# A change to a kernel

A Trainium2 kernel in Tile for eight cores. Each change is traced through the code before it is run; then its result is given, and at the end why.

## The inputs

From the reference program:

~~~python
kernel_name = 'mk_vit_tower_d1_tok_img1024_r4_5c4c7e'
~~~

The reference program's inputs, by name, type and shape, before any split over the cores:

~~~text
x: bfloat16 [64, 3, 224, 224]
L0_tok_W: bfloat16 [768, 256]
L0_attn_Wq_down: bfloat16 [256, 1024]
L0_attn_Wk_down: bfloat16 [256, 1024]
L0_attn_Wv_down: bfloat16 [256, 1024]
L0_attn_Wq_up_c: bfloat16 [64, 8]
L0_attn_Wq_up_e: bfloat16 [64, 8]
L0_attn_Wk_up_c: bfloat16 [64, 8]
L0_attn_Wk_up_e: bfloat16 [64, 8]
L0_attn_Wv_up: bfloat16 [64, 16]
L0_attn_Wc: bfloat16 [256, 256]
L0_ffn_w1: bfloat16 [1024, 256]
L0_ffn_b1: bfloat16 [1024]
L0_ffn_w2: bfloat16 [256, 1024]
L0_ffn_b2: bfloat16 [256]
~~~

## The kernel

This version passes the check below.

~~~python
from contextlib import ExitStack
import numpy as np
import ml_dtypes
import concourse.bass as bass
from concourse import mybir
from concourse.replica_groups import get_cc_xor_peer_info
BF = mybir.dt.bfloat16
FH = mybir.dt.float16
F32 = mybir.dt.float32
ACTF = mybir.ActivationFunctionType
ALU = mybir.AluOpType
AX = mybir.AxisListType
T = 196
NI = 8
PAIR = 2 * T
NG = NI // 2
LAG = 7
NTOK = NI * T
TT = 112
EPS = 1e-5
SHIFT = 24.0
M_MAX = 3.0e4
L_HI = float(np.exp(80.0))
L_LO = float(np.exp(-74.0))
def input_shard_spec():
    return {"x": (("core_a", "core_b", "hbm"), None, None, None)}
def _constants():
    bf = ml_dtypes.bfloat16
    ident = np.eye(128, dtype=np.float32)
    q = np.arange(128)[:, None]
    k = np.arange(128)[None, :]
    mask = np.where(k > q, -1e30, 0.0).astype(np.float32)
    mask4 = np.tile(mask, (1, 4))
    sel = np.zeros((128, 4, 128), np.float32)
    for g in range(4):
        for t in range(4):
            sel[32 * g + t, t, :] = -1.0
    gm = np.zeros((128, 128), np.float32)
    for g in range(4):
        b = 32 * g
        for d in range(8):
            gm[b + d, b + d] = 1.0
            for src in (8, 16):
                for dst in (8, 16):
                    gm[b + src + d, b + dst + d] = 1.0
    ones = np.full((128, 128), 1.0 / 256, np.float32)
    cen = np.zeros((128, 2, 256), np.float32)
    for c in range(2):
        for p in range(128):
            cen[p, c, :] = -1.0 / 256
            cen[p, c, c * 128 + p] += 1.0
    gneg = np.zeros((128, 128), np.float32)
    for g in range(4):
        gneg[32 * g : 32 * g + 32, 32 * g + 24] = -0.5
    bfc = np.concatenate([ident, mask4, ones, cen.reshape(128, -1), gneg], axis=1).astype(bf)
    fhc = np.concatenate([sel.reshape(128, -1), gm, ident], axis=1).astype(np.float16)
    inv = 1.0 / 10000.0 ** (np.arange(0, 8, 2, dtype=np.float32) / 8)
    fr = np.arange(T, dtype=np.float32)[:, None] * inv[None, :]
    emb = np.concatenate([fr, fr], axis=-1).T
    slot = np.concatenate([np.ones((8, T)), np.cos(emb), np.sin(emb), np.zeros((8, T))], axis=0)
    row24 = (np.arange(128) % 32 == 24).astype(np.float32)[:, None]
    tab = np.concatenate([np.tile(np.tile(slot, (4, 1)), (1, 2)), row24], axis=1).astype(np.float32)
    return bfc, fhc, tab
def kernel(tc, ins, outs):
    nc = tc.nc
    out = outs[0]
    x = ins["x"]
    bfc_np, fhc_np, tab_np = _constants()
    fhc_d = nc.inline_tensor(fhc_np, name="fhc")
    bfc_d = nc.inline_tensor(bfc_np, name="bfc")
    tab_d = nc.inline_tensor(tab_np, name="ropetab")
    with (
        tc.tile_pool(name="const", bufs=1) as cp,
        tc.tile_pool(name="wk", bufs=2) as wk,
        tc.tile_pool(name="dram", bufs=1, space=bass.MemoryType.DRAM) as dp,
        tc.tile_pool(name="mm", bufs=4, space=bass.MemoryType.PSUM) as mm,
        tc.tile_pool(name="sps", bufs=2, space=bass.MemoryType.PSUM) as sps,
    ):
        su_cm = tc.tile_pool(name="setup", bufs=1)
        su = su_cm.__enter__()
        nc.scalar.preload_act_table_set("natural_log_exp_and_others")
        xs = []
        def load_x(g, engs):
            t = su.tile([96, 14, 224], BF, name="xs", bufs=2)
            for k in range(6):
                engs[k % len(engs)].dma_start(
                    out=t[16 * k : 16 * k + 16],
                    in_=x[2 * g + k // 3, k % 3].rearrange("(py i) w -> i py w", i=16),
                )
            xs.append(t)
        hsc = [dp.tile([96, 3136], BF, name=f"scr{g}") for g in range(NG)]
        xtok = []
        wd = {}
        def permute_x(g):
            xp = su.tile([96, 3136], BF, name="xp", bufs=2)
            xpv = xp[:].rearrange("p (j py px) -> p j py px", j=16, py=14)
            xsv = xs[g][:].rearrange("p py (px j) -> p j py px", j=16)
            if g == 0:
                nc.vector.tensor_copy(xpv[:, :, 0:9], xsv[:, :, 0:9])
                nc.scalar.copy(xpv[:, :, 9:14], xsv[:, :, 9:14])
            else:
                for j in range(0, 16, 8):
                    nc.vector.tensor_copy(xpv[:, j : j + 8], xsv[:, j : j + 8])
            nc.sync.dma_start(out=hsc[g][:], in_=xp[:])
            if g == 0:
                load_wd("v", nc.sync)
            t = su.tile([98, 4, 768], BF, name="xtok", bufs=2)
            nc.sync.dma_start(
                out=t[:], in_=hsc[g][:].rearrange("p f -> (p f)").rearrange("(a p f) -> p a f", a=4, f=768)
            )
            xtok.append(t)
        ET = mybir.EngineType
        order = ExitStack()
        order.enter_context(tc.manual_schedule(engines={ET.PE, ET.Activation, ET.DVE, ET.Pool, ET.SP}))
        load_x(0, (nc.sync, nc.scalar))
        bfc = cp.tile([128, bfc_np.shape[1]], BF, name="bfc")
        nc.scalar.dma_start(out=bfc[:], in_=bfc_d[:])
        ident = bfc[:, 0:128]
        mask4 = bfc[:, 128:640]
        ones = bfc[:, 640:768]
        cen = bfc[:, 768:1280].rearrange("p (c f) -> p c f", c=2)
        gneg = bfc[:, 1280:1408]
        us = su.tile([128, 48], BF, name="us")
        uo = 0
        uoff = {}
        for n in ("q_up_c", "q_up_e", "k_up_c", "k_up_e", "v_up"):
            w = ins[f"L0_attn_W{n}"]
            d = w.shape[1]
            uoff[n] = uo
            nc.gpsimd.dma_start(out=us[:, uo : uo + d], in_=w[:, :].unsqueeze(0).to_broadcast([2, 64, d]))
            uo += d
        def load_wd(n, eng):
            wd[n] = su.tile([128, 2, 1024], BF, name=f"wd{n}")
            eng.dma_start(out=wd[n][:], in_=ins[f"L0_attn_W{n}_down"].rearrange("(k p) h -> p k h", p=128))
        load_wd("q", nc.scalar)
        permute_x(0)
        load_wd("k", nc.scalar)
        wtok = cp.tile([128, 6, 256], BF, name="wtok")
        nc.scalar.dma_start(out=wtok[:], in_=ins["L0_tok_W"].rearrange("(k p) h -> p k h", p=128))
        fhc = cp.tile([128, fhc_np.shape[1]], FH, name="fhc")
        nc.scalar.dma_start(out=fhc[:], in_=fhc_d[:])
        sel = fhc[:, 0:512].rearrange("p (t k) -> p t k", t=4)
        gmat = fhc[:, 512:640]
        identh = fhc[:, 640:768]
        tabt = cp.tile([128, PAIR + 1], F32, name="tab")
        nc.scalar.dma_start(out=tabt[:], in_=tab_d[:])
        tab = tabt[:, 0:PAIR]
        kone = tabt[:, PAIR : PAIR + 1]
        load_x(1, (nc.sync,))
        wc = cp.tile([128, 2, 256], BF, name="wc")
        w1n = su.tile([128, 8, 256], BF, name="w1n")
        w2n = su.tile([128, 2, 1024], BF, name="w2n")
        b1b = cp.tile([128, 8], BF, name="b1b")
        b1 = cp.tile([128, 8], F32, name="b1")
        b2 = cp.tile([128, 256], BF, name="b2")
        def late_loads():
            load_x(2, (nc.sync,))
            permute_x(1)
            load_x(3, (nc.sync,))
            nc.sync.dma_start(out=wc[:], in_=ins["L0_attn_Wc"].rearrange("(k p) h -> p k h", p=128))
            nc.sync.dma_start(out=w1n[:], in_=ins["L0_ffn_w1"].rearrange("(k p) d -> p k d", p=128))
            nc.sync.dma_start(out=w2n[:], in_=ins["L0_ffn_w2"].rearrange("(k p) h -> p k h", p=128))
            with nc.allow_non_contiguous_dma(reason="small bias"):
                nc.sync.dma_start(out=b1b[:], in_=ins["L0_ffn_b1"].rearrange("(k p) -> p k", p=128))
            nc.sync.dma_start(out=b2[:], in_=ins["L0_ffn_b2"].rearrange("(o d) -> o d", o=1).to_broadcast([128, 256]))
        u = {}
        for n in "qk":
            ut = cp.tile([128, 64], BF, name=f"u{n}")
            nc.gpsimd.memset(ut[:], 0.0)
            c0, e0 = uoff[f"{n}_up_c"], uoff[f"{n}_up_e"]
            for hh in range(2):
                rows = slice(64 * hh, 64 * hh + 64)
                o = 32 * hh
                nc.gpsimd.tensor_copy(ut[rows, o : o + 8], us[rows, c0 : c0 + 8])
                nc.gpsimd.tensor_copy(ut[rows, o + 8 : o + 16], us[rows, e0 : e0 + 8])
                e = us[rows, e0 : e0 + 8].rearrange("p (i two) -> p i two", two=2)
                r = ut[rows, o + 16 : o + 24].rearrange("p (i two) -> p i two", two=2)
                nc.gpsimd.tensor_scalar(r[:, :, 0], e[:, :, 1], -1.0, None, ALU.mult)
                nc.gpsimd.tensor_copy(r[:, :, 1], e[:, :, 0])
            u[n] = ut
        ut = cp.tile([128, 32], BF, name="uv")
        nc.gpsimd.memset(ut[:], 0.0)
        for hh in range(2):
            rows = slice(64 * hh, 64 * hh + 64)
            nc.gpsimd.tensor_copy(ut[rows, 16 * hh : 16 * hh + 16], us[rows, uoff["v_up"] : uoff["v_up"] + 16])
        u["v"] = ut
        eps = cp.tile([128, 1], F32, name="eps")
        nc.gpsimd.memset(eps[:], EPS)
        nshift = cp.tile([128, 1], F32, name="nshift")
        nc.gpsimd.memset(nshift[:], -SHIFT)
        onec = cp.tile([128, 1], F32, name="onec")
        nc.gpsimd.memset(onec[:], 1.0)
        vaug = [cp.tile([128, 2, 16, 17], BF, name=f"vaug{i}") for i in range(NI)]
        for i in range(NI):
            nc.gpsimd.memset(vaug[i][:, :, :, 16], 1.0)
        rcall = cp.tile([128, NG, 2, 2, 16], F32, name="rcall")
        nc.gpsimd.memset(rcall[:], 1.0)
        qas = [cp.tile([128, 4, PAIR], FH, name=f"qa{g}") for g in range(NG)]
        kas = [cp.tile([128, 4, PAIR], FH, name=f"ka{g}") for g in range(NG)]
        hts = [cp.tile([128, 2, PAIR], BF, name=f"ht{g}") for g in range(NG)]
        h1t = cp.tile([128, 2, NTOK], BF, name="h1t")
        z2t = cp.tile([128, 2, NTOK], BF, name="z2t")
        wf = {}
        for n, width in (("q", 64), ("k", 64), ("v", 32)):
            wdt = su.tile([128, 8, 256], BF, name="wdt", bufs=2)
            for i in range(2):
                ps = mm.tile([128, 8, 128], BF, name="mmt", tag="mm")
                for j in range(8):
                    nc.tensor.transpose(ps[:, j, :], wd[n][:, i, j * 128 : (j + 1) * 128], ident)
                (nc.scalar.copy if i else nc.vector.tensor_copy)(wdt[:, :, i * 128 : (i + 1) * 128], ps[:])
            wf[n] = cp.tile([128, 2, 8 * width], FH, name=f"wf{n}")
            for i in range(2):
                ps = mm.tile([128, 512], F32, name="mmt", tag="mm")
                for j in range(8):
                    nc.tensor.matmul(
                        ps[:, j * width : (j + 1) * width],
                        wdt[:, j, i * 128 : (i + 1) * 128],
                        u[n][:],
                        start=True,
                        stop=True,
                    )
                nc.scalar.activation(
                    wf[n][:, i, :], ps[:, 0 : 8 * width], ACTF.Copy, scale=0.25 if n == "q" else 1.0
                )
        w1t = cp.tile([128, 2, 1024], BF, name="w1t")
        w2t = cp.tile([128, 8, 256], BF, name="w2t")
        alpha1 = cp.tile([128, 8], F32, name="alpha1")
        alpha2 = cp.tile([128, 2], F32, name="alpha2")
        def binarize():
            nc.gpsimd.tensor_copy(b1[:], b1b[:])
            nc.vector.tensor_reduce(alpha1[:], w1n[:], AX.X, ALU.add, apply_absolute_value=True)
            nc.vector.tensor_scalar(alpha1[:], alpha1[:], 1.0 / 256, None, ALU.mult)
            yield
            nc.vector.tensor_reduce(alpha2[:], w2n[:], AX.X, ALU.add, apply_absolute_value=True)
            nc.vector.tensor_scalar(alpha2[:], alpha2[:], 1.0 / 1024, None, ALU.mult)
            yield
            s1 = su.tile([128, 8, 256], BF, name="s1")
            nc.scalar.activation(s1[:], w1n[:], ACTF.Sign)
            s2 = su.tile([128, 2, 1024], BF, name="s2")
            nc.scalar.activation(s2[:], w2n[:], ACTF.Sign)
            yield
            for i in range(2):
                nc.vector.tensor_scalar(s2[:, i, :], s2[:, i, :], alpha2[:, i : i + 1], None, ALU.mult)
            for i in range(2):
                yield
                ps = mm.tile([128, 8, 128], BF, name="mmt", tag="mm")
                for j in range(8):
                    nc.tensor.transpose(ps[:, j, :], s1[:, j, i * 128 : (i + 1) * 128], ident)
                nc.vector.tensor_copy(w1t[:, i, :], ps[:].rearrange("p j f -> p (j f)"))
                ps = mm.tile([128, 8, 128], BF, name="mmt", tag="mm")
                for j in range(8):
                    nc.tensor.transpose(ps[:, j, :], s2[:, i, j * 128 : (j + 1) * 128], ident)
                nc.vector.tensor_copy(w2t[:, :, i * 128 : (i + 1) * 128], ps[:])
        def layernorm(src, n, zdst):
            hc = []
            sq = wk.tile([128, 2, PAIR], BF, name="sq", bufs=2)
            for m in range(2):
                ps = mm.tile([128, 512], F32, name="mmt", tag="mm")
                for c in range(2):
                    nc.tensor.matmul(
                        ps[:, 0:n], cen[:, c, m * 128 : (m + 1) * 128], src(c), start=(c == 0), stop=(c == 1)
                    )
                nc.scalar.activation(sq[:, m, 0:n], ps[:, 0:n], ACTF.Square)
                hc.append(ps)
            yield
            var = mm.tile([128, 512], F32, name="mmt", tag="mm")
            for m in range(2):
                nc.tensor.matmul(var[:, 0:n], ones, sq[:, m, 0:n], start=(m == 0), stop=(m == 1))
            rstd = wk.tile([128, PAIR], F32, name="rstd", bufs=2)
            nc.scalar.activation(rstd[:, 0:n], var[:, 0:n], ACTF.Ln, bias=eps[:])
            nc.scalar.activation(rstd[:, 0:n], rstd[:, 0:n], ACTF.Exp, scale=-0.5)
            for m in range(2):
                nc.vector.tensor_tensor(zdst[:, m, 0:n], hc[m][:, 0:n], rstd[:, 0:n], op=ALU.mult)
        def front(g):
            qa, ka, ht = qas[g], kas[g], hts[g]
            xt = wk.tile([128, 6, PAIR], BF, name="xt", bufs=1)
            for fp in range(3):
                yield
                ps = mm.tile([128, 2, PAIR], BF, name="mmt", tag="mm")
                for f2 in range(2):
                    f = 2 * fp + f2
                    for a in range(4):
                        nc.tensor.transpose(
                            ps[:, f2, a * 98 : (a + 1) * 98],
                            xtok[g][:, a, f * 128 : (f + 1) * 128],
                            ident[0:98, 0:98],
                        )
                (nc.vector.tensor_copy if fp == 1 else nc.scalar.copy)(xt[:, 2 * fp : 2 * fp + 2, :], ps[:])
            for m in range(2):
                yield
                ps = mm.tile([128, 512], F32, name="mmt", tag="mm")
                for f in range(6):
                    nc.tensor.matmul(
                        ps[:, 0:PAIR], wtok[:, f, m * 128 : (m + 1) * 128], xt[:, f, :], start=(f == 0), stop=(f == 5)
                    )
                nc.scalar.copy(ht[:, m, :], ps[:, 0:PAIR])
            zt = wk.tile([128, 2, PAIR], FH, name="zt", bufs=2)
            yield
            yield from layernorm(lambda c: ht[:, c, :], PAIR, zt)
            kt = wk.tile([128, 4, PAIR], FH, name="kt", bufs=2)
            def kq(t):
                ps = sps.tile([128, 2, 512], F32, name="s", tag="s")
                for i, n in enumerate("kq"):
                    for c in range(2):
                        nc.tensor.matmul(
                            ps[:, i, 0:PAIR], wf[n][:, c, t * 128 : (t + 1) * 128], zt[:, c, :], start=(c == 0), stop=(c == 1)
                        )
                for i, dst in enumerate((kt, qa)):
                    nc.vector.tensor_tensor(dst[:, t, :], ps[:, i, 0:PAIR], tab, op=ALU.mult)
            prs = {}
            def gsum(t):
                ps = mm.tile([128, 512], F32, name="mmt", tag="mm")
                nc.tensor.matmul(ps[:, 0:PAIR], gmat, kt[:, t, :], start=True, stop=True)
                nc.scalar.activation(ka[:, t, :], ps[:, 0:PAIR], ACTF.Identity, bias=kone)
                tmp = wk.tile([128, PAIR], BF, name="tmp", bufs=2)
                prs[t] = wk.tile([128, PAIR], BF, name="pr", bufs=4)
                if t % 2:
                    nc.gpsimd.tensor_tensor(tmp[:], qa[:, t, :], ka[:, t, :], op=ALU.add)
                    nc.gpsimd.tensor_tensor(prs[t][:], tmp[:], qa[:, t, :], op=ALU.mult)
                else:
                    nc.vector.tensor_tensor(tmp[:], qa[:, t, :], ka[:, t, :], op=ALU.add)
                    nc.vector.tensor_tensor(prs[t][:], tmp[:], qa[:, t, :], op=ALU.mult)
            def mrow(t):
                ps = mm.tile([128, 512], F32, name="mmt", tag="mm")
                nc.tensor.matmul(ps[:, 0:PAIR], gneg, prs[t][:], start=True, stop=True)
                nc.vector.scalar_tensor_tensor(
                    qa[:, t, :], ps[:, 0:PAIR], -M_MAX, qa[:, t, :], op0=ALU.max, op1=ALU.add
                )
            def vproj(im):
                va = vaug[2 * g + im]
                o = im * T
                ps = mm.tile([128, 2, 256], F32, name="mmt", tag="mm")
                for kk, (k0, kn) in enumerate(((0, 128), (128, 68))):
                    for c in range(2):
                        nc.tensor.matmul(
                            ps[0:kn, kk, :], zt[:, c, o + k0 : o + k0 + kn], wf["v"][:, c, :], start=(c == 0), stop=(c == 1)
                        )
                    nc.scalar.copy(va[0:kn, kk, :, 0:16], ps[0:kn, kk, :].rearrange("p (h d) -> p h d", h=16))
            yield
            kq(0)
            yield
            kq(1)
            gsum(0)
            yield
            kq(2)
            gsum(1)
            yield
            kq(3)
            mrow(0)
            yield
            gsum(2)
            vproj(0)
            yield
            gsum(3)
            mrow(1)
            yield
            vproj(1)
            mrow(2)
            yield
            mrow(3)
            yield
        def row_max(g, im):
            qa, ka, o = qas[g], kas[g], im * T
            mr = wk.tile([128, 2, 4, 32], FH, name="mr", bufs=1)
            nc.gpsimd.memset(mr[:], 0.0)
            for gp in range(2):
                s = sps.tile([128, 2, 512], F32, name="s", tag="s")
                for a in range(2):
                    nc.tensor.matmul(s[:, a, :], ident, mask4, start=True, stop=False, skip_group_check=True)
                for t in range(4):
                    for a in range(2):
                        r = slice(32 * (2 * gp + a), 32 * (2 * gp + a) + 32)
                        nc.tensor.matmul(
                            s[:, a, t * 128 : (t + 1) * 128], qa[r, t, o : o + 128], ka[r, t, o : o + 128],
                            start=False, stop=True, skip_group_check=True,
                        )
                nc.vector.reduce_max(
                    mr[:, 0, 2 * gp : 2 * gp + 2, 0:4], s[:].rearrange("p a (t k) -> p a t k", t=4), axis=AX.X
                )
                for tp in range(2):
                    s = sps.tile([128, 2, 512], F32, name="s", tag="s")
                    for t2 in range(2):
                        t = 2 * tp + t2
                        for a in range(2):
                            r = slice(32 * (2 * gp + a), 32 * (2 * gp + a) + 32)
                            nc.tensor.matmul(
                                s[0:68, a, t2 * T : (t2 + 1) * T], qa[r, t, o + 128 : o + T], ka[r, t, o : o + T],
                                start=(t2 == 0), stop=False, skip_group_check=True,
                            )
                    for a in range(2):
                        nc.tensor.matmul(
                            s[0:68, a, 0 : 2 * T].rearrange("p (t k) -> p t k", t=2)[:, :, 128:T],
                            ident[0:68, 0:68],
                            mask4[0:68].rearrange("p (t k) -> p t k", t=4)[:, 0:2, 0:68],
                            start=False, stop=True, skip_group_check=True,
                        )
                    nc.vector.reduce_max(
                        mr[0:68, 1, 2 * gp : 2 * gp + 2, 2 * tp : 2 * tp + 2],
                        s[0:68, :, 0 : 2 * T].rearrange("p a (t k) -> p a t k", t=2),
                        axis=AX.X,
                    )
            mt = wk.tile([128, T], FH, name="mt", bufs=1)
            ps = mm.tile([128, 1024], FH, name="mmt", tag="mm")
            nc.tensor.transpose(ps[:, 0:128], mr[:, 0].rearrange("p g t -> p (g t)"), identh)
            nc.tensor.transpose(ps[:, 128:T], mr[0:68, 1].rearrange("p g t -> p (g t)"), identh[0:68, 0:68])
            nc.vector.tensor_copy(mt[:], ps[:, 0:T])
            return mt
        def attend(g, im, yt, exact):
            qa, ka, va, o = qas[g], kas[g], vaug[2 * g + im], im * T
            if exact:
                mt = row_max(g, im)
            bias = {} if exact else {"bias": nshift[:]}
            p0 = wk.tile([128, 2, 2, 2, 2, T], BF, name="p0", bufs=2)
            p1 = wk.tile([128, 2, 2, 4, 68], BF, name="p1", bufs=2)
            def scores(kn, k0, gp, ts, width, pv, n):
                s = sps.tile([128, 2, 512], F32, name="s", tag="s")
                for i, t in enumerate(ts):
                    rs = [slice(32 * (2 * gp + a), 32 * (2 * gp + a) + 32) for a in range(2)]
                    for a in range(2):
                        nc.tensor.matmul(
                            s[0:kn, a, i * width : (i + 1) * width], ka[rs[a], t, o + k0 : o + k0 + kn],
                            qa[rs[a], t, o + k0 : o + T], start=(i == 0), stop=not exact, skip_group_check=True,
                        )
                    for a in range(2 if exact else 0):
                        nc.tensor.matmul(
                            s[0:kn, a, i * width : (i + 1) * width], sel[rs[a], t, 0:kn], mt[rs[a], k0:T],
                            start=False, stop=True, skip_group_check=True,
                        )
                kw = dict(bias)
                if kw:
                    kw["bias"] = nshift[0:kn]
                nc.scalar.activation(
                    pv, s[0:kn, :, 0 : len(ts) * width].rearrange("p a (t k) -> p a t k", t=len(ts)), ACTF.Exp, **kw
                )
                pm = pv.rearrange("p a t k -> p (a t) k")[:, :, 0:kn]
                nc.gpsimd.affine_select(
                    pm, pm, pattern=[[0, 2 * len(ts)], [1, kn]], compare_op=ALU.is_ge, fill=0.0, base=0,
                    channel_multiplier=-1,
                )
            for gp in range(2):
                for tp in range(2):
                    scores(128, 0, gp, (2 * tp, 2 * tp + 1), T, p0[:, gp, tp], 4)
                    yield
                scores(68, 128, gp, (0, 1, 2, 3), 68, p1[0:68, gp], 8)
                yield
            yb = wk.tile([128, 2, 256], BF, name="yb", bufs=2)
            for qt, (q0, qn) in enumerate(((0, 128), (128, 68))):
                if qt:
                    yield
                ps = mm.tile([128, 512], F32, name="mmt", tag="mm")
                yv = ps[:, 0:272].rearrange("p (h d) -> p h d", d=17)
                for h in range(16):
                    if h and h % (8 >> qt) == 0:
                        yield
                    t, gr = h // 4, h % 4
                    pk0 = p0[:, gr // 2, t // 2, gr % 2, t % 2, q0 : q0 + qn]
                    nc.tensor.matmul(yv[0:qn, h, :], pk0, va[:, 0, h, :], start=True, stop=(qt == 0), skip_group_check=True)
                    if qt == 1:
                        nc.tensor.matmul(
                            yv[0:qn, h, :], p1[0:68, gr // 2, gr % 2, t, :], va[0:68, 1, h, :], start=False, stop=True, skip_group_check=True
                        )
                rc = rcall[0:qn, g, im, qt, :]
                nc.vector.reciprocal(rc, yv[0:qn, :, 16])
                nc.vector.tensor_tensor(
                    yb[0:qn, qt, :].rearrange("p (h d) -> p h d", h=16),
                    yv[0:qn, :, 0:16],
                    rc.unsqueeze(2).to_broadcast([qn, 16, 16]),
                    op=ALU.mult,
                )
            yield
            ps = mm.tile([128, 2, 512], BF, name="mmt", tag="mm")
            for c in range(2):
                nc.tensor.transpose(ps[:, c, 0:128], yb[:, 0, c * 128 : (c + 1) * 128], ident)
                nc.tensor.transpose(ps[:, c, 128:T], yb[0:68, 1, c * 128 : (c + 1) * 128], ident[0:68, 0:68])
            nc.scalar.copy(yt[:, :, o : o + T], ps[:, :, 0:T])
        def post(g, yt):
            gs = slice(g * PAIR, (g + 1) * PAIR)
            for m in range(2):
                if m:
                    yield
                ps = mm.tile([128, 512], F32, name="mmt", tag="mm")
                for c in range(2):
                    nc.tensor.matmul(
                        ps[:, 0:PAIR], wc[:, c, m * 128 : (m + 1) * 128], yt[:, c, :], start=(c == 0), stop=(c == 1)
                    )
                nc.vector.tensor_tensor(h1t[:, m, gs], ps[:, 0:PAIR], hts[g][:, m, :], op=ALU.add)
            yield
            yield from layernorm(lambda c: h1t[:, c, gs], PAIR, z2t[:, :, gs])
            yield
        def run(gen, n=None):
            for _ in range(1000 if n is None else n):
                if next(gen, run) is run:
                    return False
            return True
        def chain(*gens):
            for gen in gens:
                yield from gen
        def nothing():
            yield
        def steps(gen, n):
            for _ in range(n):
                run(gen, 1)
                yield
        bz = binarize()
        def xload(g):
            permute_x(g)
            yield
        ps = mm.tile([128, 512], F32, name="mmt", tag="mm")
        for _ in range(14):
            nc.tensor.matmul(ps[:], ident, mask4, start=True, stop=True)
        fronts = [front(g) for g in range(NG)]
        for slot in range(LAG * (NG - 1) + 24):
            if slot == 4:
                late_loads()
            for g in range(2, NG):
                if slot == LAG * (g - 2) + 9:
                    run(xload(g))
            for g in range(NG):
                if slot >= LAG * g:
                    run(fronts[g], 1)
        for g in range(NG):
            run(fronts[g])
        side = nothing()
        tail = None
        yts = [wk.tile([128, 2, PAIR], BF, name="yt", bufs=4) for g in range(NG)]
        for i in range(NI):
            g, im = divmod(i, 2)
            att = attend(g, im, yts[g], False)
            extra = []
            if im == 0 and g > 0:
                extra.append(post(g - 1, yts[g - 1]))
            if g == 0 or im == 1:
                extra.append(steps(bz, 2))
            run(att, 1)
            run(side, 1)
            for k in range(5):
                run(att, 1)
                if tail is not None:
                    run(tail, 1)
                run(side, 1)
            if tail is not None:
                run(tail)
            run(side)
            side = chain(*extra)
            tail = att
        run(side)
        run(bz)
        run(tail)
        run(post(NG - 1, yts[NG - 1]))
        order.close()
        okt = wk.tile([128, NG * 64], F32, name="okt", bufs=1)
        okl = wk.tile([128, NG * 64], F32, name="okl", bufs=1)
        rcf = rcall[:].rearrange("p g i q h -> p (g i q h)")
        nc.vector.tensor_scalar(okt[:], rcf, 1.0 / L_HI, None, ALU.is_ge)
        nc.vector.tensor_scalar(okl[:], rcf, 1.0 / L_LO, None, ALU.is_le)
        nc.vector.tensor_tensor(okt[:], okt[:], okl[:], op=ALU.mult)
        okm = wk.tile([128, 1], F32, name="okm", bufs=1)
        nc.vector.tensor_reduce(okm[:], okt[:], AX.X, ALU.min)
        okp = mm.tile([128, 512], F32, name="mmt", tag="mm")
        nc.tensor.matmul(okp[0:1, 0:1], onec[:], okm[:], start=True, stop=True)
        oki = wk.tile([1, 1], mybir.dt.int32, name="oki", bufs=1)
        nc.vector.tensor_copy(oki[:], okp[0:1, 0:1])
        good = nc.values_load(oki[0:1, 0:1], min_val=0, max_val=128)
        with tc.If(good < 128):
            for g in range(NG):
                yt = wk.tile([128, 2, PAIR], BF, name="yt", bufs=4)
                for im in range(2):
                    run(attend(g, im, yt, True))
                run(post(g, yt))
        su_cm.__exit__(None, None, None)
        fp_cm = tc.tile_pool(name="ffn", bufs=1)
        fp = fp_cm.__enter__()
        NA = NTOK // TT
        pieces = [(0, 4), (4, 8), (8, 12), (12, 14)]
        every = [fp.tile([TT, 8, b - a, 256], BF, name=f"every{i}") for i, (a, b) in enumerate(pieces)]
        mine = [fp.tile([TT, b - a, 256], BF, name=f"mine{i}") for i, (a, b) in enumerate(pieces)]
        for i, e in enumerate(every):
            (nc.gpsimd if i % 2 else nc.vector).memset(e[:], 0.0)
        ov = out.rearrange("b t d -> (b t) d").rearrange("(r s) d -> r s d", r=8)
        with tc.collective(
            replica_groups=[list(range(8))], shared_outs=[e[:] for e in every], sems=len(pieces)
        ) as cc:
            for pi, (a0, a1) in enumerate(pieces):
                f0, n = a0 * TT, (a1 - a0) * TT
                gt = fp.tile([128, 8, 448], BF, name="gt", bufs=1)
                for j in range(8):
                    ps = mm.tile([128, 512], F32, name="mmt", tag="mm")
                    for c in range(2):
                        nc.tensor.matmul(
                            ps[:, 0:n], w1t[:, c, j * 128 : (j + 1) * 128], z2t[:, c, f0 : f0 + n], start=(c == 0), stop=(c == 1)
                        )
                    nc.scalar.activation(
                        gt[:, j, 0:n], ps[:, 0:n], ACTF.Gelu, bias=b1[:, j : j + 1], scale=alpha1[:, j : j + 1]
                    )
                na = a1 - a0
                gv = gt[:, :, 0:n].rearrange("p j (s a) -> p j s a", a=na)
                hv = h1t[:, :, f0 : f0 + n].rearrange("p c (s a) -> p c s a", a=na)
                for a in range(na):
                    ps = mm.tile([128, 512], F32, name="mmt", tag="mm")
                    for c in range(2):
                        nc.tensor.matmul(
                            ps[0:TT, c * 128 : (c + 1) * 128],
                            hv[:, c, :, a],
                            ident,
                            start=(c == 0),
                            stop=False,
                            skip_group_check=True,
                        )
                    for j in range(8):
                        nc.tensor.matmul(
                            ps[0:TT, 0:256], gv[:, j, :, a], w2t[:, j, :], start=False, stop=(j == 7), skip_group_check=True
                        )
                    nc.vector.tensor_tensor(mine[pi][:, a, :], ps[0:TT, 0:256], b2[0:TT, :], op=ALU.add)
                for arm in tc.SwitchCoreId([mybir.EngineType.Pool], n=128):
                    r = arm.logical % 8
                    if r:
                        to = get_cc_xor_peer_info(arm.logical, r)
                        cc.remote_dma(
                            every[pi][:, r], mine[pi][:], remote_sem=cc.sems[pi],
                            pid=to.peer_pid, routing_id=to.peer_routing_id, dma_engine_mask=to.peer_dma_mask,
                        )
                    else:
                        if pi == 0:
                            cc.wait_entry_barrier(synchronizes=[e[:] for e in every])
                        total = sum(get_cc_xor_peer_info(arm.logical + k, k).peer_dma_mask.bit_count() for k in range(1, 8))
                        cc.wait_inc(cc.sems[pi], total, acquire=[every[pi][:]])
                nc.sync.dma_start(
                    out=ov[0, f0 : f0 + n].rearrange("(p a) d -> p (a d)", p=TT),
                    in_=mine[pi][:].rearrange("p a d -> p (a d)"),
                )
                for lo, hi in ((1, 4), (4, 8)):
                    nc.sync.dma_start(
                        out=ov[lo:hi, f0 : f0 + n].rearrange("r (p a) d -> p r (a d)", p=TT),
                        in_=every[pi][:, lo:hi].rearrange("p r a d -> p r (a d)"),
                    )
        fp_cm.__exit__(None, None, None)
~~~

## The check

Each version is built for the chip and then run in the instruction-level simulator with its race detector on. The run must end, and the outputs must be finite and agree with the reference within bounds. A version can fail by a data race, a semaphore race, a deadlock, NaN or inf, wrong values, a read of memory that it has not written, or a refusal by the build. The simulator fills memory that was never written with NaN and refuses most reads of bytes that still belong to an earlier tile. Tile gives a tile its slot at its first write; tiles of one tag take their slots in the order in which the code first writes them, while other ready work may be reordered; a deadlock over slots is found when the kernel is built. The race detector takes semaphore waits and drains, with what follows from them, as order. Queue order serves between TensorE's matmuls and transposes, except in the row-tile case below; on another engine it does not order a compute instruction's write after an earlier compute instruction's read, whatever the distance. It also counts as data races, when nothing orders them, two engines on one PSUM bank and 32-partition quadrant, reads included; two matmuls from different row tiles of one tiling mode into one bank and quadrant; and two Pool instructions in which different Q7 cores both read or both write the same 16 partitions, the cores being counted from each operand's start partition. A wait on an engine's compute instruction covers its earlier compute instructions. Most reads of SBUF or PSUM bytes last written under another tensor's name are refused, padding included.

## Change 1, to the kernel above

~~~diff
--- before.py
+++ after.py
@@ -574,8 +574,6 @@
         pieces = [(0, 4), (4, 8), (8, 12), (12, 14)]
         every = [fp.tile([TT, 8, b - a, 256], BF, name=f"every{i}") for i, (a, b) in enumerate(pieces)]
         mine = [fp.tile([TT, b - a, 256], BF, name=f"mine{i}") for i, (a, b) in enumerate(pieces)]
-        for i, e in enumerate(every):
-            (nc.gpsimd if i % 2 else nc.vector).memset(e[:], 0.0)
         ov = out.rearrange("b t d -> (b t) d").rearrange("(r s) d -> r s d", r=8)
         with tc.collective(
             replica_groups=[list(range(8))], shared_outs=[e[:] for e in every], sems=len(pieces)
@@ -619,6 +617,7 @@
                             every[pi][:, r], mine[pi][:], remote_sem=cc.sems[pi],
                             pid=to.peer_pid, routing_id=to.peer_routing_id, dma_engine_mask=to.peer_dma_mask,
                         )
+                        nc.gpsimd.memset(every[pi][:, 1:8].rearrange("p r a d -> p (r a d)"), 0.0)
                     else:
                         if pi == 0:
                             cc.wait_entry_barrier(synchronizes=[e[:] for e in every])
~~~

### Trace

1. The hunks, in order.
 - Hunk 1 deletes the loop that zeroes `every[0]`..`every[3]`, on VectorE for even i and Pool for odd i. It touches pool `ffn`, shapes [112, 8, 4 or 2, 256] bf16, all eight r positions.
 - Hunk 2 adds, inside the `if r:` arm after `cc.remote_dma`, a Pool memset of `every[pi][:, 1:8]`, flattened to [112, 7168] for pi 0..2 and [112, 3584] for pi 3.
 - No semaphore, PSUM bank, tag or shape changes.

2. Who runs which arm? `r = arm.logical % 8` and the peer is `get_cc_xor_peer_info(arm.logical, r)`. For logical 3, r = 3 and 3 xor 3 = 0; for 7, 7 xor 7 = 0; for 13, r = 5 and 13 xor 5 = 8. Every sender therefore targets the first core of its group, and only the r = 0 arm waits and receives. No remote write reaches a sender's own `every`.

3. Does the receiver still have each byte it reads written? Its readers are `every[pi][:, lo:hi]` with (1,4) and (4,8), so positions 1..7. Sender r writes `every[pi][:, r]` from `mine[pi][:]`, whole [112, na, 256], for r = 1..7. Position 0 is now unwritten on every core, but `ov[0, ...]` is filled from `mine[pi]`, so nobody reads it. All 7 positions are covered for pi = 0, 1, 2 and 3.

4. Is the receiver's read ordered after those writes? `cc.wait_inc(cc.sems[pi], total, acquire=[every[pi][:]])` is unchanged, with total summing the DMA mask bits of k = 1..7. Each piece has its own semaphore, so increments of piece 1 cannot fill the count of piece 0.

5. Does a sender read bytes nobody wrote? The two `nc.sync.dma_start` lines after the switch run on all cores. On sender 3 at pi = 0 they read positions 1..7; the added memset writes exactly 1..7 under the name `every0`. At pi = 3, na = 2: 7*2*256 = 3584 elements, again all that is read. The values are zeros, as the old loop left them, so sender outputs do not change.

6. Is that read ordered? The memset is on Pool and the read is on an SP queue DMA. The pair is an ordinary local write and read of one tile, which the framework tracks and turns into a semaphore wait. It is inside the Pool switch, and the DMA is outside it; the same boundary already carries the receiver's acquire to the DMA.

7. Can the memset destroy arriving data? On a sender it writes local SBUF, and step 2 shows nothing arrives there. On the receiver the `else` arm has no memset. The send reads `mine[pi]`, a different tile, so the memset cannot corrupt a send still in flight. If the local name `every[pi][:, r]` makes the tracker order the memset after the send, that only costs time: the send needs the entry handshake, not this sender's memset.

8. The deleted loop was also the first writer of `every`, over bytes freed by the `su` pool (`w1n`, `s2`, `xs` and others). What now holds off a remote write until those tiles are done? The collective names `shared_outs=[e[:] for e in every]`, and the r = 0 arm has `cc.wait_entry_barrier(synchronizes=[e[:] for e in every])`. The first declares the buffers at entry, where the readiness of the old bytes can be attached. How the collective turns this into a slot and a ready signal is not printed, so this closes only as far as those lines reach. In time, the last readers of `su` tiles are the transposes in `binarize`, finished by `run(bz)` long before.

9. Legality of the new operand. Pool writes SBUF only, start partition 0, 112 partitions, contiguous free dimension because `1:8` of the r axis with full a and d is one run; bf16 at offset 2048 or 1024 bytes is aligned. The Trainium skill bars Pool from PSUM. Space is unchanged.

10. Neighbours on Pool: before it a remote DMA, after it the next piece's switch. Memsets of pieces 0 and 1 write different tiles. All start at partition 0, so each Q7 core keeps its own 16 partitions. The receiver waits on sends; piece 1's send comes after piece 0's memset, which waits on nothing from the receiver's later work, so no cycle forms.

11. Weighing: no reader loses its writer, counts agree, and no remote write meets the memset. The riskiest new access is the remote write into a receiver's `every` with no local writer before it, closed by `shared_outs`. What remains is a builder objection to or a lost order at that first write. The forecast is a pass.

Verdict before the run: it passes the check (chance of passing: 69 in 100).

### Result

The version passed the check.

## Why change 1 passed

A near version read memory that it had not written, or went out of bounds:

~~~text
concourse.bass_interp.WorkerFailure: Worker process crashed during simulation: 2 (exit code 1)
Worker 2 raised RuntimeError: Attempt to read data for sbuf tensor every0_3858 (id: 217) accessed memory that's potentially conflicting with
- xs_402 (line 84, id: 64)
- xs_415 (line 84, id: 67)
~~~

From that version to this one:

~~~diff
--- before.py
+++ after.py
@@ -618,4 +618,5 @@
                             pid=to.peer_pid, routing_id=to.peer_routing_id, dma_engine_mask=to.peer_dma_mask,
                         )
+                        nc.gpsimd.memset(every[pi][:, 1:8].rearrange("p r a d -> p (r a d)"), 0.0)
                     else:
                         if pi == 0:
~~~

The change could most easily have broken on the seven sending cores. Remote writes fill `every[pi][:, r]` only on the r = 0 core, yet the looped `nc.sync.dma_start` after the switch is issued twice on every core and reads `every[pi][:, lo:hi]` with (1, 4) and (4, 8), positions 1 to 7. The deleted loop had written those bytes on every core.

The line that keeps it right is `nc.gpsimd.memset(every[pi][:, 1:8].rearrange("p r a d -> p (r a d)"), 0.0)` in the `if r:` arm. It writes exactly positions 1 to 7 under the name `every`, and Tile orders the later DMA after it. On the receiver, seven senders cover the same positions and `acquire=[every[pi][:]]` holds the DMA until the count arrives. Position 0 is read nowhere, because `ov[0, ...]` comes from `mine[pi]`.

The near version differs only by lacking that memset. Worker 2 was refused a read of `every0_3858` over bytes that the message gives as potentially conflicting with `xs_402` and `xs_415`, tiles of the closed `su` pool. The added line runs only in the `if r:` arm and removed the fault, so the refused core was a sender. The deciding rule is the checker's, stated in the check and seen in the message: most reads of SBUF or PSUM bytes last written under another tensor's name are refused, this DMA's among them.

On a chip. No chip run of this version is shown, and a pass in the simulator leaves that open.

The trace in hindsight. The forecast was right, and step 5 decided it: it asked whether a sender reads bytes nobody wrote and matched the memset's positions 1 to 7, 3584 elements at pi = 3, to the DMA reads. Step 5 counts as two lines the one looped line that reads `every[pi]` and is issued twice.

Step 8 rested on left-out lines: how `shared_outs` guards the receiver's first remote write over old `su` bytes is not printed. The pass settles that doubt for the simulator. Step 11 ranked that write as the riskiest access; the near run shows the failure on worker 2, at the read step 5 had closed. In step 10 the receiver's `cc.wait_inc`, by default, executes nothing and holds that core's later reads and writes of `every[pi]`, not Pool, which strengthens its no-cycle finding.

To carry over. When initialisation of a receive buffer is removed or moved in a per-core switch, list every core that runs the reads after the join, and check that each arm's core has those exact bytes written under that buffer's name, locally or by arriving data the read waits for.
